# A change to a kernel

A Trainium2 kernel in raw Bass for eight cores. Each change is traced through the code before it is run; then its result is given, and at the end why.

## The inputs

The reference program's inputs, by name, type and shape, before any split over the cores:

~~~text
r_num_features: float32 [2048, 13]
r_cat_features: int32 [2048, 26]
L0_rec_W_num: float32 [13, 64]
L0_rec_b_num: float32 [13, 64]
L0_rec_cat_tables: float32 [26, 1250, 64]
L0_rec_W_Q: float32 [3, 64, 64]
L0_rec_W_K: float32 [3, 64, 64]
L0_rec_W_V: float32 [3, 64, 64]
L0_rec_W_O: float32 [3, 64, 64]
L0_rec_W_Res: float32 [3, 64, 64]
L0_rec_W_final: float32 [1, 2496]
L0_rec_b_final: float32 [1]
~~~

## The kernel

This version passes the check below. Parts that the changes do not touch are left out, as marked.

~~~python
from contextlib import ExitStack
import concourse.bass as bass
from concourse import mybir
F32 = mybir.dt.float32
F32R = mybir.dt.float32r
I32 = mybir.dt.int32
U32 = mybir.dt.uint32
ALU = mybir.AluOpType
ACT = mybir.ActivationFunctionType
AX = mybir.AxisListType.X
B, NUM_NUM, NUM_CAT, VOCAB = 2048, 13, 26, 1250
E, L, H = 64, 3, 2
F = NUM_NUM + NUM_CAT
D = E // H
SCALE = float(D) ** -0.5
P = 128
CORES = 8
PER_CORE = B // CORES
J = 3
T = 2
G = 2
TOK = J * F
QROWS = T * F
GROUP = T * J
GROUPS = -(-PER_CORE // GROUP)
CHUNKS = -(-GROUPS // G)
PAIRS = CHUNKS // 2
COLS = CHUNKS * G * T
MAIN = 17
SAMPLES = G * J
MAIN_ROWS = MAIN * SAMPLES
REST_ROWS = (NUM_CAT - MAIN) * SAMPLES
REST_ODD = P // 2
REST_ALL = REST_ODD + REST_ROWS
CAT_COLS = MAIN_ROWS + REST_ROWS
NUM_ROWS = NUM_NUM * SAMPLES
MAIN_IDX, REST_IDX = CHUNKS * T, PAIRS * T
PARTS = -(-GROUPS * J // P)
ROWS = -(-GROUPS * J // PARTS)
AHEAD, PAST = 3, 4
STEPS = range(-AHEAD, CHUNKS + PAST)
def groups_in(c):
    return min(G, GROUPS - c * G)
def recsys_attention(nc, num, cat, tables, w_key, w_val, wres_t, w_fin, b_fin, out):
    with ExitStack() as ctx:
        def sb(name, shape, dt=F32):
            return ctx.enter_context(nc.sbuf_tensor(name, shape, dt))
        def bank(name):
            return ctx.enter_context(nc.psum_tensor(name, [P, 512], F32))
        def sem(name):
            return ctx.enter_context(nc.semaphore(name))
        def each_layer(name, layers=L):
            return [sem(f"{name}{n}") for n in range(layers)]
# ... lines 54 to 67 left out
        res_parts = [sb(f"res_{part}", [P, L - 1, T, E], F32R) for part in ("hi", "lo")]
        out_parts = [sb(f"out_{part}", [P, H, T, F], F32R) for part in ("hi", "lo")]
        fin_b = sb("fin_b", [ROWS, 1])
        ident = sb("ident", [P, P])
        same = sb("same", [P, J])
        halves = sb("halves", [P, T])
        idx = MAIN_IDX + REST_IDX
        cat_sb = sb("cat_sb", [P, idx + 2], I32)
        cat_all = sb("cat_all", [P, idx + 2])
        cat_f, main_base, rest_base = cat_all[:, 0:idx], cat_all[:, idx:idx + 1], cat_all[:, idx + 1:]
        neg_f = sb("neg_f", [P, idx])
        row_main = sb("row_main", [P, CHUNKS, T], U32)
        row_rest = sb("row_rest", [P, PAIRS, T], U32)
        num_in = sb("num_in", [NUM_ROWS, CHUNKS * T + 2 * E])
        num_sb, num_w, num_b = num_in[:, 0:CHUNKS * T], num_in[:, CHUNKS * T:CHUNKS * T + E], num_in[:, CHUNKS * T + E:]
        tok_main = sb("tok_main", [MAIN_ROWS, CHUNKS, T, E])
        tok_rest = sb("tok_rest", [REST_ALL, PAIRS, T, E])
        tok_num = sb("tok_num", [NUM_ROWS, 2, T, E])
        tok_mul = sb("tok_mul", [NUM_ROWS, T, E])
        x_hi = [sb(f"x_hi{n}", [P, G, TOK], F32R) for n in range(L)]
        x_lo = [sb(f"x_lo{n}", [P, G, TOK], F32R) for n in range(L)]
        x_diag = [sb(f"x_diag{n}", [P, G, J, T, F]) for n in range(L)]
        x_end = sb("x_end", [P, G, J, F])
        keys = [sb(f"keys{n}", [P, G, J, H, F]) for n in range(L)]
        vals = [sb(f"vals{n}", [TOK, G, T, H, E]) for n in range(L - 1)]
        probs = [sb(f"probs{n}", [QROWS, G, H, J, F]) for n in range(L)]
        top = [sb(f"top{n}", [QROWS, G, J, H]) for n in range(L)]
        den = [sb(f"den{n}", [QROWS, G, H, J]) for n in range(L)]
        inv = [sb(f"inv{n}", [QROWS, G, H, J]) for n in range(L)]
        mix = [sb(f"mix{n}", [TOK, G * H, J, T, F]) for n in range(L - 1)]
        worth = sb("worth", [QROWS, H, G, J, F])
        gain = sb("gain", [QROWS, H, G, J, F])
        skip = sb("skip", [P, G, J, F])
        num_h = sb("num_h", [QROWS, H, G, J])
        part_h = sb("part_h", [QROWS, H, G, J])
        partial = sb("partial", [QROWS, CHUNKS * G, J])
        partial_skip = sb("partial_skip", [P, CHUNKS * G, J])
        z, size, ez, y = [sb(name, [ROWS, PARTS * T]) for name in ("z", "size", "ez", "y")]
        ps_key, ps_s, ps_t = bank("ps_key"), bank("ps_s"), bank("ps_t")
        ps_val, ps_worth = bank("ps_val"), bank("ps_worth")
        ps_y = [bank(f"ps_y{n}") for n in range(L - 1)]
        ps_x = bank("ps_x")
        kq_loaded = sem("kq_loaded")
        vo_loaded = sem("vo_loaded")
        res_loaded = sem("res_loaded")
        num_loaded = sem("num_loaded")
        fin_loaded = sem("fin_loaded")
        cat_loaded = sem("cat_loaded")
        res_zeroed = sem("res_zeroed")
        blank = sem("blank")
        masks_made = sem("masks_made")
        key_prod = sem("key_prod")
        val_prod = sem("val_prod")
        out_prod = sem("out_prod")
# ... lines 122 to 126 left out
        parts_made = sem("parts_made")
        idx_step = sem("idx_step")
        mul_done = sem("mul_done")
        num_ready = sem("num_ready")
        main_in = [sem(f"main_in{k}") for k in range(4)]
        rest_in = [sem(f"rest_in{k}") for k in range(2)]
        x_turned = sem("x_turned")
# ... lines 134 to 158 left out
        y_step = sem("y_step")
        written = sem("written")
        tab_rows = tables.rearrange("c v e -> (c v) e")
        mix_t = ps_t[0:TOK, :].rearrange("p (n q) -> p n q", q=P)
        last_l = L - 1
        KEYS_MADE, VALS_MADE, RES_MADE, OUT_MADE = 1, 2, 3, 4
        def chunks_at(i):
            return [i - lag if 0 <= i - lag < CHUNKS else None for lag in range(-AHEAD, PAST + 1)]
        def even(ng):
            return ng * TOK + ng * TOK % 2
        with nc.Block() as block:
            @block.sync
            def _(sp):
                sp.dma_start(cat_sb[:], cat).then_inc(cat_loaded, 16)
                sp.dma_start(val_in[:], w_val).then_inc(vo_loaded, 16)
                sp.dma_start(fin_in[:], w_fin).then_inc(fin_loaded, 16)
                sp.wait_ge(res_zeroed, 1)
                for t in range(T):
                    sp.dma_start(res_w[E * t:E * (t + 1), :, t, :], wres_t.rearrange("l i o -> i l o")).then_inc(res_loaded, 16)
                sp.wait_ge(y_step, 6)
                sp.dma_start(out, y[:]).then_inc(written, 16)
                sp.wait_ge(written, 16)
            @block.gpsimd
            def _(pool):
                def gather_main(c, t):
                    if c >= 4:
                        pool.wait_ge(x_turned, c - 3)
                    pool.indirect_dma_start(
                        out=tok_main[:, c, t, :], out_offset=None, in_=tab_rows,
                        in_offset=bass.IndirectOffsetOnAxis(ap=row_main[0:MAIN_ROWS, c, t:t + 1], axis=0),
                    ).then_inc(main_in[c % 4], 16)
                def gather_rest(m, t):
                    if m >= 2:
                        pool.wait_ge(x_turned, 2 * m - 3)
                    pool.indirect_dma_start(
                        out=tok_rest[:, m, t, :], out_offset=None, in_=tab_rows,
                        in_offset=bass.IndirectOffsetOnAxis(ap=row_rest[0:REST_ALL, m, t:t + 1], axis=0),
                    ).then_inc(rest_in[m % 2], 16)
                def gather_next(i, k):
                    m, odd = (i + 3) // 2, (i + 3) % 2
                    if 1 <= m < PAIRS:
                        if odd == 0:
                            if k < 2:
                                gather_main(2 * m, k)
                            else:
                                gather_rest(m, 0)
                        elif k == 0:
                            gather_rest(m, 1)
                        else:
                            gather_main(2 * m + 1, k - 1)
                def multiply_numbers(c):
                    if c:
                        pool.wait_ge(num_ready, c)
                    nc.gpsimd.tensor_tensor(
                        tok_mul[:], num_w.unsqueeze(1).to_broadcast([NUM_ROWS, T, E]),
                        num_sb[:, c * T:(c + 1) * T].unsqueeze(2).to_broadcast([NUM_ROWS, T, E]),
                        ALU.mult).then_inc(mul_done, 1)
                def add_bias(c):
                    pool.wait_ge(mul_done, c + 1)
                    if c >= 2:
                        pool.wait_ge(x_turned, c - 1)
                    nc.gpsimd.tensor_tensor(tok_num[:, c % 2], tok_mul[:],
                                            num_b.unsqueeze(1).to_broadcast([NUM_ROWS, T, E]), ALU.add).then_inc(num_ready, 1)
                def multiply_skip(c):
                    pool.wait_ge(diag_ready[last_l], c + 1)
                    if c:
                        pool.wait_ge(skip_summed, c)
                    ng = groups_in(c)
                    nc.gpsimd.tensor_tensor(skip[:, 0:ng].rearrange("p g j f -> p (g j) f"),
                                            x_end[:, 0:ng].rearrange("p g j f -> p (g j) f"),
                                            skip_w[:].unsqueeze(1).to_broadcast([P, ng * J, F]), ALU.mult).then_inc(skip_ready, 1)
                def multiply_worth(c):
                    pool.wait_ge(val_ready[last_l], c + 1)
                    pool.wait_ge(exp_ready[last_l], c + 1)
                    if c:
                        pool.wait_ge(num_done, c)
                    ng = groups_in(c)
                    nc.gpsimd.tensor_tensor(gain[:, :, 0:ng].rearrange("p h g j k -> p h g (j k)"),
                                            probs[last_l][:, 0:ng].rearrange("p g h j k -> p h g (j k)"),
                                            worth[:, :, 0:ng].rearrange("p h g j k -> p h g (j k)"), ALU.mult).then_inc(gain_ready, 1)
                nc.gpsimd.memset(res_w[:], 0.0).then_inc(res_zeroed, 1)
                nc.gpsimd.memset(ident[:], 0.0)
                nc.gpsimd.memset(same[:], 1.0).then_inc(blank, 1)
                pool.wait_ge(blank, 1)
                nc.gpsimd.affine_select(out=ident[:], in_=ident[:], compare_op=ALU.not_equal, fill=1.0, base=0,
                                        pattern=[[-1, P]], channel_multiplier=1)
                nc.gpsimd.affine_select(out=same[:], in_=same[:], compare_op=ALU.is_ge, fill=0.0, base=0,
                                        pattern=[[-F, J]], channel_multiplier=1).then_inc(blank, 1)
                pool.wait_ge(blank, 2)
                nc.gpsimd.affine_select(out=same[:], in_=same[:], compare_op=ALU.is_ge, fill=0.0, base=F - 1,
                                        pattern=[[F, J]], channel_multiplier=-1)
                for x in x_diag:
                    last = nc.gpsimd.memset(x[:], 0.0)
                last.then_inc(masks_made, 1)
                pool.wait_ge(idx_step, 5)
                for t in range(T):
                    gather_main(0, t)
                pool.wait_ge(idx_step, 6)
                for t in range(T):
                    gather_rest(0, t)
                pool.wait_ge(num_loaded, 16)
                multiply_numbers(0)
                add_bias(0)
                for t in range(T):
                    gather_main(1, t)
                for i in STEPS:
# ... lines 265 to 272 left out
                    if this is not None:
                        pool.wait_ge(sub_ready[0], this + 1)
                    gather_next(i, 2)
                    if past2 is not None:
                        multiply_worth(past2)
                for k in range(4):
                    pool.wait_ge(main_in[k], 16 * T * len(range(k, CHUNKS, 4)))
                for k in range(2):
                    pool.wait_ge(rest_in[k], 16 * T * len(range(k, PAIRS, 2)))
            @block.tensor
            def _(pe):
                def turn(c):
                    m, rest = c // 2, slice(c % 2 * REST_ODD, c % 2 * REST_ODD + REST_ROWS)
                    pe.wait_ge(main_in[c % 4], 16 * T * (c // 4 + 1))
                    pe.wait_ge(rest_in[m % 2], 16 * T * (m // 2 + 1))
                    pe.wait_ge(num_ready, c + 1)
                    if c:
                        pe.wait_ge(diag_ready[0], c)
                    nc.tensor.transpose(ps_x[:, 0:MAIN_ROWS], tok_main[:, c].rearrange("p t e -> p (t e)"),
                                        ident[0:MAIN_ROWS, 0:MAIN_ROWS])
                    nc.tensor.transpose(ps_x[:, MAIN_ROWS:CAT_COLS], tok_rest[rest, m].rearrange("p t e -> p (t e)"),
                                        ident[rest, rest])
                    nc.tensor.transpose(ps_x[:, CAT_COLS:CAT_COLS + NUM_ROWS], tok_num[:, c % 2].rearrange("p t e -> p (t e)"),
                                        ident[0:NUM_ROWS, 0:NUM_ROWS]).then_inc(x_turned, 1)
                def by_parts(out, w_parts, x_parts, stop=True):
                    for k, (w, x) in enumerate(((0, 0), (0, 1), (1, 0))):
                        last = nc.tensor.matmul(out, w_parts[w], x_parts[x], start=(k == 0), stop=(stop and k == 2), skip_group_check=True)
                    return last
                def flat(parts, *at):
                    names = "abcd"[:len(parts[0].shape) - 1 - len(at)]
                    return [x[(slice(None), *at)].rearrange(f"p {' '.join(names)} -> p ({' '.join(names)})") for x in parts]
                def x_parts(n, ng):
                    return [x[:].rearrange("p g x -> p (g x)")[:, 0:even(ng)] for x in (x_hi[n], x_lo[n])]
                def project_keys(n, c):
                    ng = groups_in(c)
                    high, low = x_parts(n, ng)
                    pe.wait_ge(hi_ready[n], c + 1)
# ... lines 310 to 318 left out
                def project_values(n, c):
                    for g in range(groups_in(c)):
                        last = by_parts(ps_val[0:TOK, g * T * H * E:(g + 1) * T * H * E], (x_hi[n][:, g, :], x_lo[n][:, g, :]),
                                        flat(val_parts, n))
                    last.then_inc(val_done[n], 1)
                def project_worth(c):
                    ng = groups_in(c)
                    for h in range(H):
                        last = by_parts(ps_worth[0:QROWS, h * G * TOK:h * G * TOK + even(ng)], flat(out_parts, h), x_parts(last_l, ng))
                    last.then_inc(val_done[last_l], 1)
                def turn_probs(n, c):
                    for g in range(groups_in(c)):
                        for h in range(H):
                            k = (g * H + h) * P
                            last = nc.tensor.transpose(ps_t[0:TOK, k:k + QROWS], probs[n][:, g, h, :, :].rearrange("p j k -> p (j k)"),
                                                       ident[0:QROWS, 0:QROWS])
                    last.then_inc(t_done[n], 1)
                def score(n, c):
                    for g in range(groups_in(c)):
                        for j in range(J):
                            k = (g * J + j) * H * F
                            last = nc.tensor.matmul(ps_s[0:QROWS, k:k + H * F], x_diag[n][:, g, j, :, :].rearrange("p t q -> p (t q)"),
                                                    keys[n][:, g, j, :, :].rearrange("p h k -> p (h k)"),
                                                    start=True, stop=True, skip_group_check=True)
                    last.then_inc(s_done[n], 1)
                def skip_into(n, c):
                    ng = groups_in(c)
                    by_parts(ps_y[n][:, 0:even(ng)], flat(res_parts, n), x_parts(n, ng), stop=False)
                def mix_values(n, c):
                    for g in range(groups_in(c)):
                        for h in range(H):
                            for t in range(T):
                                last = nc.tensor.matmul(ps_y[n][E * t:E * (t + 1), g * TOK:(g + 1) * TOK], vals[n][:, g, t, h, :],
                                                        mix[n][:, g * H + h, :, t, :],
                                                        start=False, stop=(h == H - 1), skip_group_check=True)
                    last.then_inc(y_done[n], 1)
                def wait(s, count):
                    if count > 0:
                        pe.wait_ge(s, count)
# ... lines 358 to 365 left out
                for h, ps in enumerate((ps_val, ps_worth)):
# ... lines 367 to 370 left out
                    nc.tensor.matmul(ps[0:E, (L - 1) * E:L * E], wo_sb[rows, L - 1, :], wv_sb[rows, L - 1, 0, :],
                                     start=True, stop=True, skip_group_check=True).then_inc(val_prod, 1)
                pe.wait_ge(masks_made, 1)
                turn(0)
# ... lines 375 to 379 left out
                nc.tensor.matmul(ps_s[:, H * F:(H + 1) * F], wres_sb, fin_w,
                                 start=True, stop=True, skip_group_check=True).then_inc(out_prod, 1)
                keys_taken = values_taken = turned_taken = (None, 0)
                scores_taken = (out_kept, 1)
                for i in STEPS:
# ... lines 385 to 451 left out
                    if this is not None:
                        pe.wait_ge(val_ready[0], this + 1)
                        pe.wait_ge(mix_ready[0], this + 1)
                        mix_values(0, this)
                pe.wait_ge(fin_done, CHUNKS)
                pe.wait_ge(diag_ready[0], CHUNKS)
                for part in range(PARTS):
                    rows = slice(part * ROWS, (part + 1) * ROWS)
                    for x, ones in ((partial, same[0:QROWS, 0:T]), (partial_skip, halves[:])):
                        last = nc.tensor.matmul(ps_x[0:ROWS, part * T:(part + 1) * T], x[:].rearrange("p s j -> p (s j)")[:, rows], ones,
                                                start=(x is partial), stop=(x is partial_skip), skip_group_check=True)
                last.then_inc(z_done, 1)
            @block.scalar
            def _(act):
                def copy(to, of):
                    return nc.scalar.activation(to, of, ACT.Copy)
                def tokens(ng, rows):
                    return ps_x[rows, 0:G * TOK].rearrange("p (f g j) -> p g j f", g=G, j=J)[:, 0:ng]
                def sums(n, ng, rows):
                    return ps_y[n - 1][rows, 0:ng * TOK].rearrange("p (g j f) -> p g j f", g=ng, j=J)
                def take_high(n, ng, x):
                    copy(x_hi[n][:, 0:ng].rearrange("p g (j f) -> p g j f", j=J), x).then_inc(hi_ready[n], 1)
                def take_halves(n, ng, xs):
                    for t, x in enumerate(xs):
                        last = copy(x_diag[n][E * t:E * (t + 1), 0:ng, :, t, :], x)
                    last.then_inc(diag_ready[n], 1)
                half_rows = [slice(E * t, E * (t + 1)) for t in range(T)]
                def take_x_high(c):
                    ng = groups_in(c)
                    act.wait_ge(x_turned, c + 1)
                    take_high(0, ng, tokens(ng, slice(0, P)))
                def take_x_halves(c):
                    ng = groups_in(c)
                    act.wait_ge(lo_ready[0], c + 1)
                    take_halves(0, ng, [tokens(ng, rows) for rows in half_rows])
                def take_y_high(n, c):
                    ng = groups_in(c)
                    act.wait_ge(y_done[n], c + 1)
                    take_high(n + 1, ng, sums(n + 1, ng, slice(0, P)))
                def take_y_halves(n, c):
                    ng = groups_in(c)
                    act.wait_ge(lo_ready[n + 1], c + 1)
                    if n + 1 == last_l:
                        if c:
                            act.wait_ge(skip_ready, c)
                        copy(x_end[:, 0:ng], sums(n + 1, ng, slice(0, P)))
                    take_halves(n + 1, ng, [sums(n + 1, ng, rows) for rows in half_rows])
                def take_keys(n, c):
                    ng = groups_in(c)
                    act.wait_ge(key_done[n], c + 1)
                    copy(keys[n][:, 0:ng].rearrange("p g j h k -> p h (g j) k"),
                         ps_key[:, 0:H * G * TOK].rearrange("p (h n k) -> p h n k", h=H, k=F)[:, :, 0:ng * J]).then_inc(key_ready[n], 1)
                def take_values(n, c):
                    ng = groups_in(c)
                    act.wait_ge(val_done[n], c + 1)
                    copy(vals[n][:, 0:ng].rearrange("p g t h e -> p (g t h e)"), ps_val[0:TOK, 0:ng * T * H * E]).then_inc(val_ready[n], 1)
                def take_worth(c):
                    ng = groups_in(c)
                    act.wait_ge(val_done[last_l], c + 1)
                    if c:
                        act.wait_ge(gain_ready, c)
                    copy(worth[:, :, 0:ng].rearrange("p h g j k -> p h (g j k)"),
                         ps_worth[0:QROWS, 0:H * G * TOK].rearrange("p (h x) -> p h x", h=H)[:, :, 0:ng * TOK]).then_inc(val_ready[last_l], 1)
                def spread(n, c, js=range(J)):
                    k = groups_in(c) * H
                    act.wait_ge(t_done[n], c + 1)
                    for j in js:
                        last = nc.scalar.activation(mix[n][:, 0:k, j, :, :].rearrange("p n t q -> p n (t q)"), mix_t[:, 0:k, 0:QROWS],
                                                    ACT.Copy, scale=same[0:TOK, j:j + 1])
                    if j == J - 1:
                        last.then_inc(mix_ready[n], 1)
                def exponentials(n, c):
                    ng = groups_in(c)
                    act.wait_ge(sub_ready[n], c + 1)
                    nc.scalar.activation(probs[n][:, 0:ng], probs[n][:, 0:ng], ACT.Exp, scale=SCALE).then_inc(exp_ready[n], 1)
                act.dma_start(key_in[:], w_key).then_inc(kq_loaded, 16)
                act.dma_start(num_in[:], num).then_inc(num_loaded, 16)
                act.dma_start(fin_b[:], b_fin).then_inc(fin_loaded, 16)
                act.wait_ge(key_kept, H)
# ... lines 531 to 581 left out
            def _(dve):
                def sums(n, c):
                    ng = groups_in(c)
                    dve.wait_ge(exp_ready[n], c + 1)
                    nc.vector.tensor_reduce(den[n][:, 0:ng], probs[n][:, 0:ng], AX, ALU.add).then_inc(den_ready[n], 1)
                def invert(n, c):
                    ng = groups_in(c)
                    dve.wait_ge(den_ready[n], c + 1)
                    nc.vector.reciprocal(inv[n][:, 0:ng], den[n][:, 0:ng]).then_inc(inv_ready[n], 1)
                def probabilities(n, c):
                    k = groups_in(c) * H * J
                    dve.wait_ge(inv_ready[n], c + 1)
                    whole = probs[n][:].rearrange("p g h j k -> p (g h j) k")[:, 0:k]
                    nc.vector.tensor_tensor(whole, whole,
                                            inv[n][:].rearrange("p g h j -> p (g h j)")[:, 0:k].unsqueeze(2).to_broadcast([QROWS, k, F]),
                                            ALU.mult).then_inc(p_ready[n], 1)
                def maxima(n, c):
                    dve.wait_ge(s_done[n], c + 1)
                    for g in range(groups_in(c)):
                        nc.vector.tensor_reduce(top[n][:, g].rearrange("p j h -> p (j h)"),
                                                ps_s[0:QROWS, g * J * H * F:(g + 1) * J * H * F].rearrange("p (r k) -> p r k", k=F),
                                                AX, ALU.max).then_inc(top_ready[n], 1)
                def subtract(n, c):
                    for g in range(groups_in(c)):
                        dve.wait_ge(top_ready[n], c * G + (g + 1))
                        last = nc.vector.tensor_tensor(
                            probs[n][:, g].rearrange("p h j k -> p j h k"),
                            ps_s[0:QROWS, g * J * H * F:(g + 1) * J * H * F].rearrange("p (j h k) -> p j h k", j=J, h=H),
                            top[n][:, g].unsqueeze(3).to_broadcast([QROWS, J, H, F]), ALU.subtract)
                    last.then_inc(sub_ready[n], 1)
                def low_part(n, c):
                    ng = groups_in(c)
                    dve.wait_ge(hi_ready[n], c + 1)
                    if n:
                        whole = ps_y[n - 1][:, 0:ng * TOK].rearrange("p (g j f) -> p g j f", g=ng, j=J)
                    else:
                        whole = ps_x[:, 0:G * TOK].rearrange("p (f g j) -> p g j f", g=G, j=J)[:, 0:ng]
                    nc.vector.tensor_tensor(x_lo[n][:, 0:ng].rearrange("p g (j f) -> p g j f", j=J), whole,
                                            x_hi[n][:, 0:ng].rearrange("p g (j f) -> p g j f", j=J), ALU.subtract).then_inc(lo_ready[n], 1)
                def skip_logits(c):
                    ng = groups_in(c)
                    dve.wait_ge(skip_ready, c + 1)
                    nc.vector.tensor_reduce(partial_skip[:, c * G:c * G + ng, :].rearrange("p g j -> p (g j)"),
                                            skip[:, 0:ng].rearrange("p g j f -> p (g j) f"), AX, ALU.add).then_inc(skip_summed, 1)
                def head_logits(c):
                    ng = groups_in(c)
                    dve.wait_ge(gain_ready, c + 1)
                    nc.vector.tensor_reduce(num_h[:, :, 0:ng], gain[:, :, 0:ng], AX, ALU.add).then_inc(num_done, 1)
                def head_means(c):
                    ng = groups_in(c)
                    dve.wait_ge(inv_ready[last_l], c + 1)
                    dve.wait_ge(num_done, c + 1)
                    nc.vector.tensor_tensor(part_h[:, :, 0:ng], num_h[:, :, 0:ng], inv[last_l][:, 0:ng].rearrange("p g h j -> p h g j"),
                                            ALU.mult).then_inc(part_done, 1)
                def add_heads(c):
                    ng = groups_in(c)
                    dve.wait_ge(part_done, c + 1)
                    nc.vector.tensor_tensor(partial[:, c * G:c * G + ng, :], part_h[:, 0, 0:ng], part_h[:, 1, 0:ng],
                                            ALU.add).then_inc(fin_done, 1)
                for x in (key_w, val_w, out_w, halves):
                    nc.vector.memset(x[:], 0.0)
                dve.wait_ge(cat_loaded, 16)
                nc.vector.tensor_copy(cat_all[:], cat_sb[:]).then_inc(idx_step, 1)
                dve.wait_ge(idx_step, 1)
                nc.vector.tensor_scalar(neg_f[:], cat_f, 0.0, float(VOCAB), ALU.is_lt, ALU.mult).then_inc(idx_step, 1)
                dve.wait_ge(idx_step, 2)
                nc.vector.tensor_tensor(neg_f[:], cat_f, neg_f[:], ALU.add).then_inc(idx_step, 1)
                dve.wait_ge(idx_step, 3)
                nc.vector.tensor_scalar(cat_f, neg_f[:], 0.0, float(VOCAB - 1), ALU.max, ALU.min).then_inc(idx_step, 1)
                dve.wait_ge(idx_step, 4)
                nc.vector.tensor_scalar(row_main[:].rearrange("p c t -> p (c t)"), cat_f[:, 0:MAIN_IDX], main_base, None,
                                        ALU.add).then_inc(idx_step, 1)
                nc.vector.tensor_scalar(row_rest[:].rearrange("p m t -> p (m t)"), cat_f[:, MAIN_IDX:], rest_base, None,
                                        ALU.add).then_inc(idx_step, 1)
                for x in (partial, partial_skip):
                    nc.vector.memset(x[:, GROUPS:, :], 0.0)
                for t in range(T):
                    nc.vector.memset(halves[E * t:E * (t + 1), t:t + 1], 1.0)
                for h, ps in enumerate((ps_key, ps_t)):
                    dve.wait_ge(key_prod, h + 1)
                    for t in range(T):
                        half = slice(E * t, E * (t + 1))
                        last = nc.vector.tensor_copy(key_w[half, :, h, t, :], ps[half, 0:L * E].rearrange("p (n x) -> p n x", n=L))
                    last.then_inc(key_kept, 1)
                for h, ps in enumerate((ps_val, ps_worth)):
                    dve.wait_ge(val_prod, h + 1)
                    for t in range(T):
                        half = slice(E * t, E * (t + 1))
                        last = nc.vector.tensor_copy(val_w[half, :, t, h, :], ps[half, 0:(L - 1) * E].rearrange("p (n x) -> p n x", n=L - 1))
                    last.then_inc(val_kept, 1)
                for h, ps in enumerate((ps_val, ps_worth)):
                    last = nc.vector.tensor_copy(mixed_w[:, h, :, :], ps[0:E, (L - 1) * E:L * E].unsqueeze(1).to_broadcast([E, T, E]))
                last.then_inc(mixed_kept, 1)
                def low_weights(k, whole, parts):
                    dve.wait_ge(hi_made, k)
                    nc.vector.tensor_tensor(parts[1][:], whole[:], parts[0][:], ALU.subtract).then_inc(parts_made, 1)
                low_weights(KEYS_MADE, key_w, key_parts)
                low_part(0, 0)
                low_weights(VALS_MADE, val_w, val_parts)
                dve.wait_ge(out_prod, 1)
                for t in range(T):
                    half = slice(E * t, E * (t + 1))
# ... lines 684 to 687 left out
                for i in STEPS:
# ... lines 689 to 722 left out
                    if ahead1:
                        low_part(0, ahead1)
                dve.wait_ge(fin_loaded, 16 * 2)
                dve.wait_ge(z_done, 1)
                nc.vector.tensor_scalar(z[:], ps_x[0:ROWS, 0:PARTS * T], fin_b[:, 0:1], None, ALU.add).then_inc(y_step, 1)
                dve.wait_ge(y_step, 1)
                nc.vector.scalar_tensor_tensor(out=size[:], in0=z[:], scalar=-1.0, in1=z[:], op0=ALU.mult, op1=ALU.max).then_inc(y_step, 1)
                dve.wait_ge(e_done, 1)
                nc.vector.tensor_scalar(y[:], ez[:], 1.0, None, ALU.add).then_inc(y_step, 1)
                nc.vector.scalar_tensor_tensor(out=z[:], in0=z[:], scalar=0.0, in1=ez[:], op0=ALU.is_ge,
                                               op1=ALU.max).then_inc(y_step, 1)
                dve.wait_ge(y_step, 3)
                nc.vector.reciprocal(size[:], y[:]).then_inc(y_step, 1)
                dve.wait_ge(y_step, 5)
                nc.vector.tensor_tensor(y[:], z[:], size[:], ALU.mult).then_inc(y_step, 1)
def kernel(**inputs):
    import numpy as np
    import concourse.bacc as bacc
    from concourse.bass_utils import run_bass_kernel_spmd as run
    a = {k.removeprefix("L0_rec_"): np.asarray(v) for k, v in inputs.items()}
    order = np.minimum(np.arange(COLS * J), PER_CORE - 1)
    def by_category(x):
        rows = x[order].reshape(CHUNKS, G, T, J, NUM_CAT).transpose(4, 1, 3, 0, 2).reshape(CAT_COLS, CHUNKS, T)
        main, rest = np.zeros((P, CHUNKS, T), np.int32), np.zeros((P, PAIRS, T), np.int32)
        main[:MAIN_ROWS] = rows[:MAIN_ROWS]
        rest[:REST_ROWS] = rows[MAIN_ROWS:, 0::2]
        rest[REST_ODD:REST_ALL] = rows[MAIN_ROWS:, 1::2]
        return np.concatenate([main.reshape(P, -1), rest.reshape(P, -1)], axis=1)
    def by_number(x):
        return np.ascontiguousarray(x[order].reshape(CHUNKS, G, T, J, NUM_NUM).transpose(4, 1, 3, 0, 2).reshape(NUM_ROWS, CHUNKS * T))
    fin = a["W_final"].reshape(F, E)
    shared = {
        "tables": a["cat_tables"],
        "w_key": np.stack([a["W_K"]] * T + [a["W_Q"]]).transpose(2, 1, 0, 3),
        "w_val": np.stack([a["W_V"]] * T + [a["W_O"].transpose(0, 2, 1)]).transpose(2, 1, 0, 3),
        "wres_t": a["W_Res"][:L - 1].transpose(0, 2, 1),
        "w_fin": np.concatenate([fin[NUM_NUM:].T, fin[:NUM_NUM].T] + [a["W_Res"][L - 1]] * T, axis=1),
        "b_fin": np.repeat(a["b_final"][None], ROWS, axis=0),
    }
    shared = {k: np.ascontiguousarray(v) for k, v in shared.items()}
    first_row = np.repeat(np.arange(NUM_CAT, dtype=np.int32) * VOCAB, SAMPLES)
    base = np.zeros((P, 2), np.int32)
    base[:MAIN_ROWS, 0] = first_row[:MAIN_ROWS]
    base[:REST_ROWS, 1] = base[REST_ODD:REST_ALL, 1] = first_row[MAIN_ROWS:]
    num_weights = np.concatenate([np.repeat(a[name], SAMPLES, axis=0) for name in ("W_num", "b_num")], axis=1)
    cores = []
    for c in range(CORES):
        mine = slice(c * PER_CORE, (c + 1) * PER_CORE)
        cores.append({"num": np.concatenate([by_number(a["r_num_features"][mine]), num_weights], axis=1),
                      "cat": np.concatenate([by_category(a["r_cat_features"][mine]), base], axis=1)} | shared)
    nc = bacc.Bacc("TRN2", target_bir_lowering=False, num_devices=CORES)
    args = [nc.dram_tensor(f"in_{name}", x.shape, mybir.dt.from_np(x.dtype), kind="ExternalInput").ap() for name, x in cores[0].items()]
    args.append(nc.dram_tensor("out_y", (ROWS, PARTS * T), F32, kind="ExternalOutput").ap())
    recsys_attention(nc, *args)
    r = run(nc, [{f"in_{k}": v for k, v in x.items()} for x in cores], core_ids=list(range(CORES)))
    def in_order(y):
        rows = np.asarray(y).reshape(ROWS, PARTS, T).transpose(1, 0, 2).reshape(-1, T)[:GROUPS * J]
        return rows.reshape(GROUPS, J, T).transpose(0, 2, 1).reshape(-1)[:PER_CORE]
    return np.ascontiguousarray(np.concatenate([in_order(x["out_y"]) for x in r.results]))
~~~

## The check

Each version is built for the chip and then run in the instruction-level simulator with its race detector on. The run must end, and the outputs must be finite and agree with the reference within bounds. A version can fail by a data race, a semaphore race, a deadlock, NaN or inf, wrong values, a read of memory that it has not written, or a refusal by the build. The simulator fills memory that was never written with NaN and refuses most reads of bytes that still belong to an earlier tile.

## Change 1, to the kernel above

~~~diff
--- before.py
+++ after.py
@@ -24,17 +24,17 @@
 GROUP = T * J
 GROUPS = -(-PER_CORE // GROUP)
 CHUNKS = -(-GROUPS // G)
-PAIRS = CHUNKS // 2
-COLS = CHUNKS * G * T
+NT = G * T
+COLS = CHUNKS * NT
+CAT_ROWS = J * NUM_CAT
+NUM_ROWS = J * NUM_NUM
 MAIN = 17
-SAMPLES = G * J
-MAIN_ROWS = MAIN * SAMPLES
-REST_ROWS = (NUM_CAT - MAIN) * SAMPLES
+MAIN_GROUP = MAIN * J
+REST_GROUP = CAT_ROWS - MAIN_GROUP
+MAIN_ROWS, REST_ROWS = G * MAIN_GROUP, G * REST_GROUP
 REST_ODD = P // 2
 REST_ALL = REST_ODD + REST_ROWS
-CAT_COLS = MAIN_ROWS + REST_ROWS
-NUM_ROWS = NUM_NUM * SAMPLES
-MAIN_IDX, REST_IDX = CHUNKS * T, PAIRS * T
+PAIRS = CHUNKS // 2
 PARTS = -(-GROUPS * J // P)
 ROWS = -(-GROUPS * J // PARTS)
 AHEAD, PAST = 3, 4
@@ -71,19 +71,17 @@
         ident = sb("ident", [P, P])
         same = sb("same", [P, J])
         halves = sb("halves", [P, T])
-        idx = MAIN_IDX + REST_IDX
-        cat_sb = sb("cat_sb", [P, idx + 2], I32)
-        cat_all = sb("cat_all", [P, idx + 2])
-        cat_f, main_base, rest_base = cat_all[:, 0:idx], cat_all[:, idx:idx + 1], cat_all[:, idx + 1:]
-        neg_f = sb("neg_f", [P, idx])
+        main_sb, rest_sb = [sb(name, [P, COLS], I32) for name in ("main_sb", "rest_sb")]
+        main_f, rest_f, neg_f = [sb(name, [P, COLS]) for name in ("main_f", "rest_f", "neg_f")]
+        base_sb, base_f = sb("base_sb", [P, 2], I32), sb("base_f", [P, 2])
         row_main = sb("row_main", [P, CHUNKS, T], U32)
         row_rest = sb("row_rest", [P, PAIRS, T], U32)
-        num_in = sb("num_in", [NUM_ROWS, CHUNKS * T + 2 * E])
+        num_in = sb("num_in", [G * NUM_ROWS, CHUNKS * T + 2 * E])
         num_sb, num_w, num_b = num_in[:, 0:CHUNKS * T], num_in[:, CHUNKS * T:CHUNKS * T + E], num_in[:, CHUNKS * T + E:]
         tok_main = sb("tok_main", [MAIN_ROWS, CHUNKS, T, E])
         tok_rest = sb("tok_rest", [REST_ALL, PAIRS, T, E])
-        tok_num = sb("tok_num", [NUM_ROWS, 2, T, E])
-        tok_mul = sb("tok_mul", [NUM_ROWS, T, E])
+        tok_num = sb("tok_num", [G * NUM_ROWS, 2, T, E])
+        tok_mul = sb("tok_mul", [G * NUM_ROWS, T, E])
         x_hi = [sb(f"x_hi{n}", [P, G, TOK], F32R) for n in range(L)]
         x_lo = [sb(f"x_lo{n}", [P, G, TOK], F32R) for n in range(L)]
         x_diag = [sb(f"x_diag{n}", [P, G, J, T, F]) for n in range(L)]
@@ -112,7 +110,11 @@
         res_loaded = sem("res_loaded")
         num_loaded = sem("num_loaded")
         fin_loaded = sem("fin_loaded")
-        cat_loaded = sem("cat_loaded")
+        main_loaded = sem("main_loaded")
+        rest_loaded = sem("rest_loaded")
+        base_loaded = sem("base_loaded")
+        idx_blank = sem("idx_blank")
+        base_made = sem("base_made")
         res_zeroed = sem("res_zeroed")
         blank = sem("blank")
         masks_made = sem("masks_made")
@@ -162,6 +164,7 @@
         mix_t = ps_t[0:TOK, :].rearrange("p (n q) -> p n q", q=P)
         last_l = L - 1
         KEYS_MADE, VALS_MADE, RES_MADE, OUT_MADE = 1, 2, 3, 4
+        MAIN_IDX_MADE, REST_IDX_MADE = 5, 10
         def chunks_at(i):
             return [i - lag if 0 <= i - lag < CHUNKS else None for lag in range(-AHEAD, PAST + 1)]
         def even(ng):
@@ -169,7 +172,19 @@
         with nc.Block() as block:
             @block.sync
             def _(sp):
-                sp.dma_start(cat_sb[:], cat).then_inc(cat_loaded, 16)
+                for g in range(G):
+                    rows, skip = slice(g * MAIN_GROUP, (g + 1) * MAIN_GROUP), g * T
+                    sp.dma_start(main_sb[rows, 0:COLS - skip], cat[0:MAIN_GROUP, skip:COLS]).then_inc(main_loaded, 16)
+                sp.wait_ge(idx_blank, 2)
+                for g in range(G):
+                    rows = slice(g * MAIN_GROUP, (g + 1) * MAIN_GROUP)
+                    sp.dma_start(base_sb[rows, 0:1], cat[0:MAIN_GROUP, COLS:], allow_slow_non_contiguous=True).then_inc(base_loaded, 16)
+                for odd in range(2):
+                    for g in range(G):
+                        first, skip = odd * REST_ODD + g * REST_GROUP, (odd * G + g) * T
+                        rows = slice(first, first + REST_GROUP)
+                        sp.dma_start(rest_sb[rows, 0:COLS - skip], cat[MAIN_GROUP:, skip:COLS]).then_inc(rest_loaded, 16)
+                        sp.dma_start(base_sb[rows, 1:2], cat[MAIN_GROUP:, COLS:], allow_slow_non_contiguous=True).then_inc(base_loaded, 16)
                 sp.dma_start(val_in[:], w_val).then_inc(vo_loaded, 16)
                 sp.dma_start(fin_in[:], w_fin).then_inc(fin_loaded, 16)
                 sp.wait_ge(res_zeroed, 1)
@@ -189,7 +204,7 @@
                     ).then_inc(main_in[c % 4], 16)
                 def gather_rest(m, t):
                     if m >= 2:
-                        pool.wait_ge(x_turned, 2 * m - 3)
+                        pool.wait_ge(x_turned, 2 * m - 2)
                     pool.indirect_dma_start(
                         out=tok_rest[:, m, t, :], out_offset=None, in_=tab_rows,
                         in_offset=bass.IndirectOffsetOnAxis(ap=row_rest[0:REST_ALL, m, t:t + 1], axis=0),
@@ -210,15 +225,15 @@
                     if c:
                         pool.wait_ge(num_ready, c)
                     nc.gpsimd.tensor_tensor(
-                        tok_mul[:], num_w.unsqueeze(1).to_broadcast([NUM_ROWS, T, E]),
-                        num_sb[:, c * T:(c + 1) * T].unsqueeze(2).to_broadcast([NUM_ROWS, T, E]),
+                        tok_mul[:], num_w.unsqueeze(1).to_broadcast([G * NUM_ROWS, T, E]),
+                        num_sb[:, c * T:(c + 1) * T].unsqueeze(2).to_broadcast([G * NUM_ROWS, T, E]),
                         ALU.mult).then_inc(mul_done, 1)
                 def add_bias(c):
                     pool.wait_ge(mul_done, c + 1)
                     if c >= 2:
                         pool.wait_ge(x_turned, c - 1)
                     nc.gpsimd.tensor_tensor(tok_num[:, c % 2], tok_mul[:],
-                                            num_b.unsqueeze(1).to_broadcast([NUM_ROWS, T, E]), ALU.add).then_inc(num_ready, 1)
+                                            num_b.unsqueeze(1).to_broadcast([G * NUM_ROWS, T, E]), ALU.add).then_inc(num_ready, 1)
                 def multiply_skip(c):
                     pool.wait_ge(diag_ready[last_l], c + 1)
                     if c:
@@ -250,10 +265,10 @@
                 for x in x_diag:
                     last = nc.gpsimd.memset(x[:], 0.0)
                 last.then_inc(masks_made, 1)
-                pool.wait_ge(idx_step, 5)
+                pool.wait_ge(idx_step, MAIN_IDX_MADE)
                 for t in range(T):
                     gather_main(0, t)
-                pool.wait_ge(idx_step, 6)
+                pool.wait_ge(idx_step, REST_IDX_MADE)
                 for t in range(T):
                     gather_rest(0, t)
                 pool.wait_ge(num_loaded, 16)
@@ -282,18 +297,21 @@
             @block.tensor
             def _(pe):
                 def turn(c):
+                    ng = groups_in(c)
                     m, rest = c // 2, slice(c % 2 * REST_ODD, c % 2 * REST_ODD + REST_ROWS)
+                    x = ps_x[:, 0:G * TOK].rearrange("p (g x) -> p g x", g=G)
                     pe.wait_ge(main_in[c % 4], 16 * T * (c // 4 + 1))
                     pe.wait_ge(rest_in[m % 2], 16 * T * (m // 2 + 1))
                     pe.wait_ge(num_ready, c + 1)
                     if c:
                         pe.wait_ge(diag_ready[0], c)
-                    nc.tensor.transpose(ps_x[:, 0:MAIN_ROWS], tok_main[:, c].rearrange("p t e -> p (t e)"),
+                    nc.tensor.transpose(x[:, :, 0:MAIN_GROUP], tok_main[:, c].rearrange("p t e -> p (t e)"),
                                         ident[0:MAIN_ROWS, 0:MAIN_ROWS])
-                    nc.tensor.transpose(ps_x[:, MAIN_ROWS:CAT_COLS], tok_rest[rest, m].rearrange("p t e -> p (t e)"),
+                    nc.tensor.transpose(x[:, :, MAIN_GROUP:CAT_ROWS], tok_rest[rest, m].rearrange("p t e -> p (t e)"),
                                         ident[rest, rest])
-                    nc.tensor.transpose(ps_x[:, CAT_COLS:CAT_COLS + NUM_ROWS], tok_num[:, c % 2].rearrange("p t e -> p (t e)"),
-                                        ident[0:NUM_ROWS, 0:NUM_ROWS]).then_inc(x_turned, 1)
+                    rows = ng * NUM_ROWS
+                    nc.tensor.transpose(x[:, 0:ng, CAT_ROWS:TOK],
+                                        tok_num[0:rows, c % 2].rearrange("p t e -> p (t e)"), ident[0:rows, 0:rows]).then_inc(x_turned, 1)
                 def by_parts(out, w_parts, x_parts, stop=True):
                     for k, (w, x) in enumerate(((0, 0), (0, 1), (1, 0))):
                         last = nc.tensor.matmul(out, w_parts[w], x_parts[x], start=(k == 0), stop=(stop and k == 2), skip_group_check=True)
@@ -466,7 +484,7 @@
                 def copy(to, of):
                     return nc.scalar.activation(to, of, ACT.Copy)
                 def tokens(ng, rows):
-                    return ps_x[rows, 0:G * TOK].rearrange("p (f g j) -> p g j f", g=G, j=J)[:, 0:ng]
+                    return ps_x[rows, 0:ng * TOK].rearrange("p (g f j) -> p g j f", g=ng, j=J)
                 def sums(n, ng, rows):
                     return ps_y[n - 1][rows, 0:ng * TOK].rearrange("p (g j f) -> p g j f", g=ng, j=J)
                 def take_high(n, ng, x):
@@ -615,7 +633,7 @@
                     if n:
                         whole = ps_y[n - 1][:, 0:ng * TOK].rearrange("p (g j f) -> p g j f", g=ng, j=J)
                     else:
-                        whole = ps_x[:, 0:G * TOK].rearrange("p (f g j) -> p g j f", g=G, j=J)[:, 0:ng]
+                        whole = ps_x[:, 0:ng * TOK].rearrange("p (g f j) -> p g j f", g=ng, j=J)
                     nc.vector.tensor_tensor(x_lo[n][:, 0:ng].rearrange("p g (j f) -> p g j f", j=J), whole,
                                             x_hi[n][:, 0:ng].rearrange("p g (j f) -> p g j f", j=J), ALU.subtract).then_inc(lo_ready[n], 1)
                 def skip_logits(c):
@@ -638,21 +656,29 @@
                     dve.wait_ge(part_done, c + 1)
                     nc.vector.tensor_tensor(partial[:, c * G:c * G + ng, :], part_h[:, 0, 0:ng], part_h[:, 1, 0:ng],
                                             ALU.add).then_inc(fin_done, 1)
+                nc.vector.memset(base_sb[:], 0).then_inc(idx_blank, 1)
+                nc.vector.memset(rest_sb[:], 0).then_inc(idx_blank, 1)
                 for x in (key_w, val_w, out_w, halves):
                     nc.vector.memset(x[:], 0.0)
-                dve.wait_ge(cat_loaded, 16)
-                nc.vector.tensor_copy(cat_all[:], cat_sb[:]).then_inc(idx_step, 1)
-                dve.wait_ge(idx_step, 1)
-                nc.vector.tensor_scalar(neg_f[:], cat_f, 0.0, float(VOCAB), ALU.is_lt, ALU.mult).then_inc(idx_step, 1)
-                dve.wait_ge(idx_step, 2)
-                nc.vector.tensor_tensor(neg_f[:], cat_f, neg_f[:], ALU.add).then_inc(idx_step, 1)
-                dve.wait_ge(idx_step, 3)
-                nc.vector.tensor_scalar(cat_f, neg_f[:], 0.0, float(VOCAB - 1), ALU.max, ALU.min).then_inc(idx_step, 1)
-                dve.wait_ge(idx_step, 4)
-                nc.vector.tensor_scalar(row_main[:].rearrange("p c t -> p (c t)"), cat_f[:, 0:MAIN_IDX], main_base, None,
-                                        ALU.add).then_inc(idx_step, 1)
-                nc.vector.tensor_scalar(row_rest[:].rearrange("p m t -> p (m t)"), cat_f[:, MAIN_IDX:], rest_base, None,
-                                        ALU.add).then_inc(idx_step, 1)
+                def make_rows(steps, raw, whole, base, rows, k):
+                    ps = slice(0, base.shape[0])
+                    idx, neg = [x[ps].rearrange("p (n x) -> p n x", x=k)[:, :, 0:T] for x in (whole, neg_f)]
+                    nc.vector.tensor_copy(idx, raw[ps].rearrange("p (n x) -> p n x", x=k)[:, :, 0:T]).then_inc(idx_step, 1)
+                    dve.wait_ge(idx_step, steps + 1)
+                    nc.vector.tensor_scalar(neg, idx, 0.0, float(VOCAB), ALU.is_lt, ALU.mult).then_inc(idx_step, 1)
+                    dve.wait_ge(idx_step, steps + 2)
+                    nc.vector.tensor_tensor(neg, idx, neg, ALU.add).then_inc(idx_step, 1)
+                    dve.wait_ge(idx_step, steps + 3)
+                    nc.vector.tensor_scalar(idx, neg, 0.0, float(VOCAB - 1), ALU.max, ALU.min).then_inc(idx_step, 1)
+                    dve.wait_ge(idx_step, steps + 4)
+                    nc.vector.tensor_scalar(rows[ps], idx, base, None, ALU.add).then_inc(idx_step, 1)
+                dve.wait_ge(base_loaded, 16 * 3 * G)
+                nc.vector.tensor_copy(base_f[:], base_sb[:]).then_inc(base_made, 1)
+                dve.wait_ge(main_loaded, 16 * G)
+                dve.wait_ge(base_made, 1)
+                make_rows(0, main_sb, main_f, base_f[0:MAIN_ROWS, 0:1], row_main, G * T)
+                dve.wait_ge(rest_loaded, 16 * 2 * G)
+                make_rows(MAIN_IDX_MADE, rest_sb, rest_f, base_f[0:REST_ALL, 1:2], row_rest, 2 * G * T)
                 for x in (partial, partial_skip):
                     nc.vector.memset(x[:, GROUPS:, :], 0.0)
                 for t in range(T):
@@ -742,14 +768,9 @@
     a = {k.removeprefix("L0_rec_"): np.asarray(v) for k, v in inputs.items()}
     order = np.minimum(np.arange(COLS * J), PER_CORE - 1)
     def by_category(x):
-        rows = x[order].reshape(CHUNKS, G, T, J, NUM_CAT).transpose(4, 1, 3, 0, 2).reshape(CAT_COLS, CHUNKS, T)
-        main, rest = np.zeros((P, CHUNKS, T), np.int32), np.zeros((P, PAIRS, T), np.int32)
-        main[:MAIN_ROWS] = rows[:MAIN_ROWS]
-        rest[:REST_ROWS] = rows[MAIN_ROWS:, 0::2]
-        rest[REST_ODD:REST_ALL] = rows[MAIN_ROWS:, 1::2]
-        return np.concatenate([main.reshape(P, -1), rest.reshape(P, -1)], axis=1)
+        return np.ascontiguousarray(x[order].reshape(COLS, J, NUM_CAT).transpose(2, 1, 0).reshape(CAT_ROWS, COLS))
     def by_number(x):
-        return np.ascontiguousarray(x[order].reshape(CHUNKS, G, T, J, NUM_NUM).transpose(4, 1, 3, 0, 2).reshape(NUM_ROWS, CHUNKS * T))
+        return np.ascontiguousarray(x[order].reshape(CHUNKS, G, T, J, NUM_NUM).transpose(1, 4, 3, 0, 2).reshape(G * NUM_ROWS, CHUNKS * T))
     fin = a["W_final"].reshape(F, E)
     shared = {
         "tables": a["cat_tables"],
@@ -760,11 +781,9 @@
         "b_fin": np.repeat(a["b_final"][None], ROWS, axis=0),
     }
     shared = {k: np.ascontiguousarray(v) for k, v in shared.items()}
-    first_row = np.repeat(np.arange(NUM_CAT, dtype=np.int32) * VOCAB, SAMPLES)
-    base = np.zeros((P, 2), np.int32)
-    base[:MAIN_ROWS, 0] = first_row[:MAIN_ROWS]
-    base[:REST_ROWS, 1] = base[REST_ODD:REST_ALL, 1] = first_row[MAIN_ROWS:]
-    num_weights = np.concatenate([np.repeat(a[name], SAMPLES, axis=0) for name in ("W_num", "b_num")], axis=1)
+    base = np.repeat(np.arange(NUM_CAT, dtype=np.int32) * VOCAB, J)[:, None]
+    num_weights = np.concatenate([np.repeat(a[name], J, axis=0) for name in ("W_num", "b_num")], axis=1)
+    num_weights = np.concatenate([num_weights] * G)
     cores = []
     for c in range(CORES):
         mine = slice(c * PER_CORE, (c + 1) * PER_CORE)
~~~

### Trace

**Step 1. Hunks in order.**
- Constants: NT = 4, COLS = 88, CAT_ROWS = 78, NUM_ROWS = 39, MAIN_GROUP = 51, REST_GROUP = 27, MAIN_ROWS = 102, REST_ROWS = 54, REST_ALL = 118, CHUNKS = 22, PAIRS = 11.
- SBUF: `main_sb`, `rest_sb`, `main_f`, `rest_f`, `neg_f` [128, 88], and `base_sb`, `base_f` [128, 2], replace `cat_sb`, `cat_all`. The number buffers get G * 39 = 78 partitions, as before.
- Semaphores: `cat_loaded` goes. `main_loaded`, `rest_loaded`, `base_loaded`, `idx_blank`, `base_made` come.
- SP: ten DMAs replace one.
- - Pool: `gather_rest` waits for 2m - 2; the index waits become 5 and 10.
- PE `turn`: strided outputs in `ps_x`, (g, x) layout.
- ACT `tokens` and DVE `low_part`: the (g f j) view.
- DVE: two memsets and `make_rows`.
- Host: `cat` is [78, 89]; numbers are ordered g, feature, j.

**Step 2. Are the bytes of `main_sb` all written before they are read?** With g = 0, rows 0:51 take columns 0:88. With g = 1, rows 51:102 get columns 0:86 from `cat[0:51, 2:88]`. Columns 86:88 of those rows, and rows 102:128, stay unwritten. `make_rows` uses `ps = slice(0, base.shape[0])`, which is 0:102, and `rearrange("p (n x) -> p n x", x=k)[:, :, 0:T]` with k = 4: columns 0, 1, 4, 5, ..., 84, 85. The highest is 85, just inside the written 86. No unwritten byte is read.

**Step 3. The same for `rest_sb`.** The first rows are 0, 27, 64 and 91, with skips 0, 2, 4 and 6. The last one writes columns 0:82 of rows 91:118. k = 8 gives 11 blocks, whose highest columns are 80 and 81. Rows 54:64 lie inside `ps` = 0:118 and no DMA writes them; `nc.vector.memset(rest_sb[:], 0)` does. `base_sb` is zeroed too, so rows 54:64 gather table row 0, which is valid, and `rest` leaves these rows out of the transposes.

**Step 4. Memset against DMA.** The main loads touch no memset buffer. `sp.wait_ge(idx_blank, 2)` stands before every base and rest load, and the two increments come from the two DVE memsets. Each memset byte is therefore finished before its DMA is issued. DVE reaches the memsets without a wait, so SP cannot be held in a cycle.

**Step 5. Counts.** `main_loaded`: 2 DMAs, 32, against `16 * G` = 32. `base_loaded`: 2 + 4 = 6, 96, against `16 * 3 * G` = 96. `rest_loaded`: 4, 64, against 64. Each wait asks for the full total, and the Trainium skill's DMA page says that only the full count means that all data landed. An intermediate sum of several DMAs is never used.

**Step 6. Do the indices name the right sample?** Host column s = 4c + 2g + t, row = category * 3 + j. `main_sb` row 51g + r, column 4c + t holds host column 4c + t + 2g. For c = 21, g = 1, t = 1 the read is column 85, source 87, the last. For rest, column 8m + t plus skip 4·odd + 2g gives chunk 2m + odd. For m = 10, odd = 1, g = 1, t = 1: 81 + 6 = 87. Both agree. The base column repeats category * 1250 three times, in the same row order.

**Step 7. `make_rows` chain on DVE.** The first call increments `idx_step` 1 to 5, the second 6 to 10. Each dependent instruction waits for its predecessor: steps + 1 to steps + 4. `base_f` is closed by `dve.wait_ge(base_made, 1)`. `neg_f` is shared: its last main reader is the clamp, increment 4, waited for before the final add. The second call writes `neg_f` only after `idx_step` 6. No overlap remains. All operands start at partition 0, so the two-input quadrant hazard does not arise. The output dtype U32 and the pointer scalar match the removed form. Pool's waits for 5 and 10 are the final adds.

**Step 8. Can the stronger wait in `gather_rest` deadlock?** For m = 2, `gather_next` issues t = 0 at i = 1, k = 2, after `pool.wait_ge(sub_ready[0], this + 1)`, which is 2. That means chunk 1 has been scored and so already turned: `x_turned` at least 2 = 2m - 2. For general m, i = 2m - 3 and the preceding wait covers chunk 2m - 3, whose turn is increment 2m - 2. For m = 10, i = 17: chunk 17 subtracted, 18 turns. The t = 1 part comes at the next step with the same threshold. The new wait is already met. It also makes both turns of pair m - 2 finish before `rest_in[m % 2]` is reused, a tighter order than 2m - 3.

**Step 9. Layout in `ps_x`.** For g, columns 117g + 0:51 are main, 51:78 rest, 78:117 numbers. `x[:, :, 0:51]` has 2 × 51 = 102 elements for 102 input rows, g outermost in both; rest has 2 × 27 = 54; numbers 2 × 39 = 78. Token f*3 + j is what "p (g f j)" reads. All 234 columns stay in one bank.

Chunk 21 has ng = 1: the number transpose writes 117-column group 0 from `tok_num[0:39]`, and the readers use 0:117. Columns 195:234 keep older data that no reader views.

**Step 10. Are strided transpose outputs legal?** The Trainium skill warns that pairs land astray for transposes of 1- or 2-byte elements; these are fp32, outside that warning. Its PSUM page says that non-contiguous access only slows. Clearing the bank's bits does not change data, and the transposes do not accumulate. Whether the builder takes a 3-D output against a 2-D input, the Trainium skill does not say; `mix_values` gives a matmul a 3-D moving operand with a 2-D output, so differing ranks do occur.

**Step 11. Reuse of `ps_x` and of the number buffers.** `turn(c)` still waits for `diag_ready[0]` ≥ c; the halves follow `lo_ready[0]`, so the ACT and DVE readers are done. `tok_num` keeps `x_turned` ≥ c - 1. Host weights are tiled G times in g-major order, matching `by_number`.

**Step 12. Build limits.** SBUF grows by about 1 KB per partition and semaphores by four net. `allow_slow_non_contiguous=True` on the [51, 1] and [27, 1] loads is a builder argument whose handling is not printed. `project_keys` is partly left out and its interface is unchanged.

**Step 13. Weighing.** No fault follows from the printed lines. The riskiest new access is the shifted read of `main_sb` and `rest_sb`, closed by `[:, :, 0:T]`, which stops at columns 85 and 81. The residual risk is a build refusal of the 3-D transpose output or of the DMA argument. The forecast is a pass.

Verdict before the run: it passes the check (chance of passing: 86 in 100).

### Result

The version failed with a data race.

~~~text
PsumBankConflict: PSUM bank conflict (core 0): PE WRITE(ps_x) and the earlier PE WRITE(ps_x) both use PSUM bank 7, partitions 0-31, and nothing orders them: the earlier instruction is PE instruction #1718 and engine PE is only synchronized with PE instructions through #1681. PSUM collision: two Tensor Engine matmuls from different row tiles (stationary operands at SBUF partitions 64 and 0, tiling mode 64x128) write the same PSUM bank quadrant (partitions 0-127 and 0-127) without ordering. The PE array runs different row tiles of one tiling mode concurrently; on trn2 this is NRT error 1004 (PSUM_COLLISION) at 4 or more fp32 columns per matmul and silently wrong sums at 1-2 columns.
Prior Instruction I-3121 :  PE Matmult out=[dt.float32@ps_x_set+51:[[512, 128], [117, 2], [1, 27]]] in=[dt.float32@ident_set+8256:[[128, 54], [1, 54]], dt.float32@tok_rest_set+91392:[[1408, 54], [1, 128]]] start_tensor_calc=True stop_tensor_calc=True is_transpose=True tile_size=(64, 128) tile_position=(64, 0) 
Current Instruction I-3122 :  PE Matmult out=[dt.float32@ps_x_set+78:[[512, 128], [1, 39]]] in=[dt.float32@ident_set:[[128, 39], [1, 39]], dt.float32@tok_num_set+128:[[256, 39], [1, 128]]] start_tensor_calc=True stop_tensor_calc=True is_transpose=True tile_size=(64, 128) tile_position=(0, 0)  update:S[x_turned]++1
~~~

## Trying a fix

The message names two fp32 transposes into bank 7: I-3121 reads `tok_rest` with 54 rows from partition 64, I-3122 reads `tok_num` with 39 rows from partition 0. Offset 91392 is 64 * 1408 + 10 * 128, so m = 10 on the odd side, chunk 21. GROUPS is 43, hence `groups_in(21)` is 1 and `rows = ng * NUM_ROWS` is 39. That fits a 64-row tile at (0, 0), beside the rest tile at (64, 0), in one tiling mode; queue order does not separate their writes. With ng = 2 the 78 rows exceed 64. The removed form always used 78. The repair must keep the last transpose in the full-height tile. Transposing all G * NUM_ROWS rows does so without splitting the bank; the host's `order` clamp and `add_bias` already fill them.

~~~diff
--- before.py
+++ after.py
@@ -298,5 +298,4 @@
             def _(pe):
                 def turn(c):
-                    ng = groups_in(c)
                     m, rest = c // 2, slice(c % 2 * REST_ODD, c % 2 * REST_ODD + REST_ROWS)
                     x = ps_x[:, 0:G * TOK].rearrange("p (g x) -> p g x", g=G)
@@ -310,7 +309,6 @@
                     nc.tensor.transpose(x[:, :, MAIN_GROUP:CAT_ROWS], tok_rest[rest, m].rearrange("p t e -> p (t e)"),
                                         ident[rest, rest])
-                    rows = ng * NUM_ROWS
-                    nc.tensor.transpose(x[:, 0:ng, CAT_ROWS:TOK],
-                                        tok_num[0:rows, c % 2].rearrange("p t e -> p (t e)"), ident[0:rows, 0:rows]).then_inc(x_turned, 1)
+                    nc.tensor.transpose(x[:, :, CAT_ROWS:TOK], tok_num[:, c % 2].rearrange("p t e -> p (t e)"),
+                                        ident[0:G * NUM_ROWS, 0:G * NUM_ROWS]).then_inc(x_turned, 1)
                 def by_parts(out, w_parts, x_parts, stop=True):
                     for k, (w, x) in enumerate(((0, 0), (0, 1), (1, 0))):
~~~

Chunk 21 now issues the same three transpose shapes as every earlier odd chunk, and none of those was reported. The output holds 2 * 39 = 78 columns for 78 input rows, so counts and semaphores stay as they are. Columns 195:234 get clamped samples that no reader views, and `diag_ready[0]` has already released them. What remains is a fault in the last chunk's later work that the stop at I-3122 hid. Chance of passing: 93 in 100.

The patched version passed the check.

The pass bears out that a full-height number transpose in chunk 21 cures the fault: the two row tiles no longer meet, and no wait is added. The try's "must" is too strong: making PE wait for the rest transpose to complete before the 39-row transpose would also order the two writes; that was not run. It gives up only the change's shortened transpose for a short last chunk; the (g, x) layout and the new index loads stay. The printed lines show no other place to mend. The pass does not cover a chip, on which the patched version was not run.

## Why change 1 failed

The deciding rule is in the message and on the PSUM page that step 10 cites: different row tiles of one tiling mode run concurrently and may not write one bank and quadrant together. Before the change, `ident[0:NUM_ROWS, 0:NUM_ROWS]` with a fixed `NUM_ROWS` protected these lines in every chunk. A chip would be harmed by an overlap: the page measured error 1004 at four or more columns, and both transposes here write more. Not run on a chip.

The trace in hindsight. Step 9 stopped short. It wrote that "the number transpose writes 117-column group 0 from `tok_num[0:39]`", which is true, but it checked only columns and bank, and did not ask whether successive PE writes into that bank are ordered. Step 10 then tested strides and element size, and no step tested row tiles.

The printed code was enough to ask that question: `rest` starts at `REST_ODD` for odd chunks, chunk 21 is odd and short, and no wait stands between the transposes. In the odd chunks before 21 the number transpose is too tall for a 64-row tile; in even chunks the rest operand starts at partition 0.

Step 1 also miscounts: SP issues twelve new loads (2 main, 6 base, 4 rest), not ten, as step 5's own sums show. Step 13's "No fault follows from the printed lines" is false. Its ranking missed the fault too: it named the shifted index reads as the riskiest access, and kept as residual risk a build refusal, which did not come.

To carry over. When a change alters the row count or start partition of a matmul's or transpose's operands, in a short last chunk too, recompute the row tile of each stationary operand. Where PE writes to one PSUM bank and quadrant come from different row tiles of one tiling mode, check that a wait orders them, or choose shapes that avoid the meeting.
